# A change to a kernel

A Trainium2 kernel in raw Bass. Each change is traced through the code before it is run; then its result is given, and at the end why.

## The inputs

The reference program's inputs, by name, type and shape:

~~~text
x: float32 [12500, 128]
src: int32 [212500]
dst: int32 [212500]
edge_weight: float32 [212500]
L0_gnn_W1: float32 [128, 64]
L0_gnn_a_src1: float32 [64]
L0_gnn_a_dst1: float32 [64]
L0_gnn_b1: float32 [64]
L0_gnn_W2: float32 [64, 128]
L0_gnn_a_src2: float32 [128]
L0_gnn_a_dst2: float32 [128]
L0_gnn_b2: float32 [128]
L1_gnn_Wq: float32 [128, 128]
L1_gnn_bq: float32 [128]
L1_gnn_Wk: float32 [128, 128]
L1_gnn_bk: float32 [128]
L1_gnn_Wv: float32 [128, 128]
L1_gnn_bv: float32 [128]
L1_gnn_Wskip: float32 [128, 128]
L1_gnn_bskip: float32 [128]
L1_gnn_Wo: float32 [128, 128]
L1_gnn_bo: float32 [128]
L1_gnn_g1: float32 [128]
L1_gnn_b1: float32 [128]
L1_gnn_Wf1: float32 [128, 512]
L1_gnn_bf1: float32 [512]
L1_gnn_Wf2: float32 [512, 128]
L1_gnn_bf2: float32 [128]
L1_gnn_g2: float32 [128]
L1_gnn_b2: float32 [128]
L2_gnn_Wm: float32 [257, 128]
L2_gnn_bm: float32 [128]
L2_gnn_W1: float32 [256, 128]
L2_gnn_b1: float32 [128]
L2_gnn_W2: float32 [128, 128]
L2_gnn_b2: float32 [128]
~~~

## The kernel

This version passes the check below. Parts that the changes do not touch are left out, as marked.

~~~python
import concourse.bass as bass
from concourse import mybir
from contextlib import ExitStack
P = 128
# ... lines 5 to 10 stand in the diff
BANK = 512
BIG = 1e30
C_IN = 128
HID = 64
ROW1 = HID + 2
HEADS = 8
HD = C_IN // HEADS
# ... lines 18 to 20 left out
SLOPE = 0.2
# ... lines 22 to 37 left out
    where, at = {}, 0
# ... lines 39 to 42 left out
def build(nc, t, out):
    fp32, i32 = mybir.dt.float32, mybir.dt.int32
    ALU, ACT, AX = mybir.AluOpType, mybir.ActivationFunctionType, mybir.AxisListType
    DVE_ONLY, SP_ONLY = (mybir.EngineType.DVE,), (mybir.EngineType.SP,)
    ds = bass.ds
    N = t["x"].shape[0]
    E = t["src"].shape[0]
    NCH, NG = chunk_counts(E)
# ... lines 51 to 53 left out
    _, CONST = constants()
# ... lines 55 to 57 left out
        def __init__(self):
            super().__init__()
            phases[0] += 1
            self.number = phases[0]
            self.semaphores = []
# ... lines 63 to 76 left out
    def sbuf(ctx, name, shape, dt=fp32):
        return ctx.enter_context(nc.sbuf_tensor(f"{name}_{ctx.number}", list(shape), dt))
    def psum(ctx, name, shape):
        return ctx.enter_context(nc.psum_tensor(f"{name}_{ctx.number}", list(shape), fp32))
# ... lines 81 to 83 left out
    def wait(eng, semaphore, value):
        if not isinstance(value, int) or value > 0:
            eng.wait_ge(semaphore, value)
# ... lines 87 to 95 left out
    def groups_loop(eng, body):
        for g in range(NG):
            body(g, g % SLOTS)
# ... lines 99 to 106 left out
        def __init__(self, eng, semaphore, past=None):
            self.eng, self.semaphore, self.per_turn, self.past = eng, semaphore, 0, past
# ... lines 109 to 120 left out
        def link(self, instruction, apart=False):
            self.note(instruction)
            self.settle(apart)
    def uses(g, slot):
        return g // SLOTS if isinstance(g, int) else (g - slot) // SLOTS
# ... lines 126 to 132 left out
    table1 = dram("table1", (N, ROW1))
# ... lines 134 to 138 left out
    kv_rows = dram("kv_rows", (N, 2 * C_IN))
    h2_T = dram("h2_T", (C_IN, N))
    zs_rows = dram("zs_rows", (N, C_IN))
    h3_rows = dram("h3_rows", (N, C_IN))
# ... lines 143 to 148 left out
    src_idx = sbuf(whole, "src_idx", [P, NCH], i32)
    def const(name, rows=P, cols=None):
        at, n = CONST[name]
        return consts[0:rows, at:at + (cols or n)]
    ident, iota, ones = const("ident"), const("iota"), const("ones")
# ... lines 154 to 183 left out
        def __init__(self, ctx, name, s):
            self.stats = sbuf(ctx, f"{name}_stats{s}", [NT, 6])
            self.mean_var = sbuf(ctx, f"{name}_mean_var{s}", [NT, 2])
            self.std = sbuf(ctx, f"{name}_std{s}", [NT, 1])
            self.rstd = sbuf(ctx, f"{name}_rstd{s}", [NT, 1])
# ... lines 189 to 371 left out
                    def link(instruction):
                        done[0] += 1
                        instruction.then_inc(steps, 1)
                        dve.wait_ge(steps, done[0])
# ... lines 376 to 536 left out
                    def score(n):
                        wait(dve, src_ready, n - 1)
                        wait(dve, dst_turned, n - 1)
                        dve.wait_ge(parts_ready, n + 1)
                        nc.vector.tensor_reduce(scores[n % 2][:], parts[n % 2][:], axis=AX.X, op=ALU.add).then_inc(scores_ready, 1)
# ... lines 542 to 601 left out
        def __init__(self, ctx, name, eps):
            buffers = lambda n, *shape: [sbuf(ctx, f"{name}_{n}{m}", list(shape)) for m in range(2)]
            self.eps = eps
            self.stats = buffers("stats", NT, WIDE, 6)
            self.mean_var = buffers("mean_var", NT, WIDE, 2)
            self.std, self.rstd, self.shift = (buffers(n, NT, WIDE) for n in ("std", "rstd", "shift"))
            self.stats_ready, self.var_ready, self.std_ready, self.rstd_ready, self.shift_ready = (
                sem(ctx, f"{name}_{n}") for n in ("stats_ready", "var_ready", "std_ready", "rstd_ready", "shift_ready"))
# ... lines 610 to 620 left out
        def factors(self, dve, n, shift=True):
# ... lines 622 to 627 left out
        def act_scale(self, act, n, to, rows, kind=ACT.Identity):
# ... lines 629 to 822 left out
    class Softmax:
        def __init__(self, ctx, heads, begun):
            self.heads, self.rows, self.begun = heads, heads * G, begun
            H, R = self.heads, self.rows
# ... lines 827 to 832 left out
            self.last = sbuf(ctx, "last", [R, G])
            self.over_chunks = [sbuf(ctx, f"over_chunks{n}", [H, G + 1]) for n in range(SLOTS)]
            self.before = sbuf(ctx, "before", [R, 1])
            self.before_all = sbuf(ctx, "before_all", [R, G])
            self.expo = sbuf(ctx, "expo", [R, P + 1])
            self.exps = sbuf(ctx, "exps", [R, P + 1])
            self.scales = sbuf(ctx, "scales", [R, G])
            self.rescale = [sbuf(ctx, f"rescale{n}", [P, G]) for n in range(SLOTS)]
            self.turned = psum(ctx, "turned", [R, P])
            self.small = psum(ctx, "small", [P, 3 * G + R])
            if heads == 1:
                self.pick_chunk, self.pick_head = const("ident", R, G), const("ones", R, 1)
                self.pick_row, self.pick_feature = const("ones", 1, R), const("ones", R, P)
            else:
                self.pick_chunk, self.pick_head = const("chunk_of_row"), const("head_of_row")
                self.pick_row, self.pick_feature = const("row_of_head", H), const("feature_of_row")
            names = ("score_ready", "turned_ready", "last_ready", "by_head", "running", "by_row",
                     "shifted", "exps_ready", "scales_ready", "by_edge", "weights_ready")
            (self.score_ready, self.turned_ready, self.last_ready, self.by_head, self.running,
             self.by_row, self.shifted, self.exps_ready, self.scales_ready, self.by_edge,
             self.weights_ready) = (sem(ctx, n) for n in names)
            self.structure_in = [sem(ctx, f"structure_in{n}") for n in range(SLOTS)]
            self.LOADS = 3
        def load(self, sp, g, slot):
# ... lines 857 to 862 left out
            sp.dma_start(self.one[slot][:], over_partitions(one_seg[ds(g * G, G)], H)).then_inc(mine, 16)
# ... lines 864 to 867 left out
        def dve_last(self, dve, chain, g, slot):
            dve.wait_ge(self.structure_in[slot], (uses(g, slot) + 1) * (16 * self.LOADS))
            dve.wait_ge(self.turned_ready, g + 1)
            chain.link(nc.vector.tensor_tensor_scan(self.run_max[:], self.start[slot][:], self.turned[:], -BIG, ALU.add, ALU.max))
            nc.vector.tensor_scalar(self.last[:], self.pick_chunk, self.run_max[:, P - 1:P], None, ALU.mult).then_inc(self.last_ready, 1)
        def dve_running(self, dve, chain, g, slot):
            H, before = self.heads, self.over_chunks[(slot - 1) % SLOTS]
            now = self.over_chunks[slot]
            nc.vector.tensor_copy(now[:, 0:1], before[:, G:G + 1])
            dve.wait_ge(self.by_head, g + 1)
            nc.vector.tensor_tensor_scan(now[:, 1:G + 1], self.one[slot][:], self.small[0:H, 0:G], before[:, G:G + 1], ALU.add, ALU.max).then_inc(self.running, 1)
# ... lines 879 to 895 left out
        def dve_shift(self, dve, chain, g, slot):
            self.dve_before(dve, chain, g)
            self.dve_pick_before(chain)
            self.dve_maxima(chain, slot)
            self.dve_shifts(chain, slot)
            self.dve_exponents(chain)
        def dve_scales(self, dve, g):
            dve.wait_ge(self.exps_ready, g + 1)
            nc.vector.tensor_scalar(self.scales[:], self.pick_chunk, self.exps[:, P:P + 1], None, ALU.mult).then_inc(self.scales_ready, 1)
        def pe_turn(self, pe, g):
            pe.wait_ge(self.begun, 1)
            pe.wait_ge(self.score_ready, g + 1)
            nc.tensor.transpose(self.turned[:], self.score[:], ident).then_inc(self.turned_ready, 1)
        def pe_by_head(self, pe, g):
            pe.wait_ge(self.begun, 1)
            pe.wait_ge(self.last_ready, g + 1)
            nc.tensor.matmul(self.small[0:self.heads, 0:G], self.pick_head, self.last[:], start=True, stop=True).then_inc(self.by_head, 1)
        def pe_by_row(self, pe, g, slot):
            pe.wait_ge(self.begun, 1)
            pe.wait_ge(self.running, g + 1)
            nc.tensor.matmul(self.small[0:self.rows, G:2 * G], self.pick_row, self.over_chunks[slot][:, 0:G], start=True, stop=True).then_inc(self.by_row, 1)
        def pe_by_edge(self, pe, g):
            R = self.rows
            pe.wait_ge(self.begun, 1)
            pe.wait_ge(self.exps_ready, g + 1)
            nc.tensor.transpose(self.small[:, 3 * G:3 * G + R], self.exps[:, 0:P], ident[0:R, 0:R])
            pe.wait_ge(self.begun, 1)
            pe.wait_ge(self.scales_ready, g + 1)
            nc.tensor.matmul(self.small[:, 2 * G:3 * G], self.pick_feature, self.scales[:], start=True, stop=True).then_inc(self.by_edge, 1)
        def act_exp(self, act, g):
            act.wait_ge(self.shifted, g + 1)
            nc.scalar.activation(self.exps[:], self.expo[:], ACT.Exp).then_inc(self.exps_ready, 1)
        def edge_weights(self):
# ... lines 929 to 948 stand in the diff
            skip_runtime_bounds_check_because="a dst, or N for padding")
# ... lines 950 to 959 stand in the diff
            weight = [sbuf(ctx, f"weight{n}", [P, G]) for n in range(SLOTS)]
            dst_score = [sbuf(ctx, f"dst_score{n}", [P, G]) for n in range(SLOTS)]
            picked = sbuf(ctx, "picked", [P, 2, P])
            raw_score = sbuf(ctx, "raw_score", [P, G])
            minus = [sbuf(ctx, f"minus{n}", [P, G]) for n in range(SLOTS)]
            hot = [sbuf(ctx, f"hot{j}", [P, QUAD, P]) for j in range(QUADS)]
            pad_weight = sbuf(ctx, "pad_weight", [1, EP - E])
            copied = sem(ctx, "copied")
            window = psum(ctx, "window", [P, QUADS, QUAD, P])
# ... lines 969 to 975 stand in the diff
                    sp.dma_start(local[:], dst_local).then_inc(fixed_in, 16)
                    sp.dma_start(copies[:], last_local).then_inc(fixed_in, 16)
                    sp.dma_start(base[:], win_base.rearrange("(a c) -> a c", a=1)).then_inc(fixed_in, 16)
                    if first:
# ... lines 980 to 982 left out
                    def body(g, slot):
                        sm.load(sp, g, slot)
                        if first:
                            ap = chunk_starts(g)
                            by_head = bass.AP(ap.tensor, ap.offset, [list(ap.ap[0]), [0, HEADS], list(ap.ap[1])])
                            sp.dma_start(seg_start[ds(g * G, G), :, :], by_head).then_inc(copied, 16)
                    groups_loop(sp, body)
                    if first:
# ... lines 991 to 997 stand in the diff
                    if first:
                        nc.vector.memset(pad_weight[:], 0.0)
# ... lines 1000 to 1004 left out
                    nc.vector.tensor_scalar(copies[:], copies[:], 0.0, 1.0, ALU.is_ge, ALU.add).then_inc(begun, 1)
                    dve.wait_ge(begun, 2)
                    def pick(c, k, slot, at):
                        return nc.vector.scalar_tensor_tensor(
                            picked[:, k % 2, :], iota, local[:, ds(c, 1)], acc[:, 1, ds(at, P)],
                            ALU.is_equal, ALU.mult, accum_out=dst_score[slot][:, k:k + 1])
                    done = [0]
                    def pick_first(c0, slot):
                        for q in range(0, G, 4):
                            at = load_bases(base, c0 + q, 4, DVE_ONLY)
                            for k in range(q, q + 4):
# ... lines 1016 to 1080 stand in the diff
                            k = j * QUAD + n
# ... lines 1082 to 1129 stand in the diff
            BASES = 6
            base = sbuf(ctx, "base", [1, BASES * G], i32)
            base_in = [sem(ctx, f"base_in{n}") for n in range(BASES)]
            q_win = [sbuf(ctx, f"q_win{n}", [P, QUAD, C_IN]) for n in range(2)]
            hot_T = [sbuf(ctx, f"hot_T{n}", [P, QUAD, P]) for n in range(2)]
            hot_T_ps = psum(ctx, "hot_T_ps", [P, QUAD, P])
            q_edge = psum(ctx, "q_edge", [P, QUAD, C_IN])
            window = psum(ctx, "window", [P, QUAD, PAIR, 2 * P])
            local_in = [sem(ctx, f"local_in{n}") for n in range(SLOTS)]
            q_win_in = [sem(ctx, f"q_win_in{n}") for n in range(2)]
            steps, distance, hot_ready, hot_T_turned, hot_T_ready, q_expanded, multiplied = (
                sem(ctx, n) for n in ("steps", "distance", "hot_ready", "hot_T_turned", "hot_T_ready",
                                      "q_expanded", "multiplied"))
            v_weighted, summed, added = (sem(ctx, n) for n in ("v_weighted", "summed", "added"))
            last_weights = sem(ctx, "last_weights")
            there = lambda g: not isinstance(g, int) or 0 <= g < NG
            def quad(g, slot, j):
                return g + j // QUADS, (slot + j // QUADS) % SLOTS, j % QUADS
            with nc.Block() as block:
                @block.sync
                def _(sp):
# ... lines 1151 to 1156 left out
                    def load_group(g, slot):
                        wait(sp, hot_ready, (g - SLOTS + 1) * QUADS)
                        sp.wait_ge(begun, 1)
                        sp.dma_start(local[slot][:], dst_local[:, ds(g * G, G)]).then_inc(local_in[slot], 16)
                        sm.load(sp, g, slot)
                    def load_q(g, j):
# ... lines 1163 to 1165 left out
                        for k in range(QUAD):
                            sp.dma_start(q_win[j % 2][:, k, :], q_rows[ds(at[k], P), :]).then_inc(q_win_in[j % 2], 16)
                    def body(g, slot):
                        load_group(g, slot)
                        if g + 2 < NG:
                            load_base(g + 2)
                        if not isinstance(g, int) or g >= 1:
                            load_q(g - 1, 1)
                            load_q(g - 1, 2)
                            load_q(g - 1, 3)
                        load_q(g, 0)
                    groups_loop(sp, body)
                    for j in range(1, QUADS):
# ... lines 1179 to 1185 stand in the diff
                    sm.dve_begin().then_inc(begun, 1)
# ... lines 1187 to 1198 stand in the diff
                            out_.rearrange("e (c h) -> e c h", h=HEADS),
                            k_rows.rearrange("e c (h d) -> e c h d", d=HD), axis=AX.X, op=ALU.add)
                        if j == QUADS - 1:
                            last.then_inc(sm.score_ready, 1)
                    def add(g, slot, j, n, at):
                        k = j * QUAD + n
                        if k % PAIR == 0:
                            dve.wait_ge(summed, g * PAIRS + (k // PAIR + 1))
                        wait(dve, added, g * G + k)
                        win = acc[:, :, ds(at[n], P)]
                        nc.vector.scalar_tensor_tensor(
                            win, win, sm.rescale[slot][:, k:k + 1],
# ... lines 1211 to 1217 stand in the diff
                        before = (slot - 1) % SLOTS
                        if there(g):
                            chain.turn(g)
                        for j in range(QUADS):
                            ahead, adding = quad(g, slot, j + 2), quad(g - 1, before, j - 1)
# ... lines 1223 to 1227 left out
                            if there(adding[0]):
                                dve.wait_ge(base_in[adding[0] % BASES], 16 * (adding[0] // BASES + 1))
# ... lines 1230 to 1266 left out
                def _(act):
# ... lines 1268 to 1293 left out
                    def body(g, slot):
                        behind = (slot + 1) % SLOTS
                        for j in range(QUADS):
                            ahead = quad(g, slot, j + 3)
# ... lines 1298 to 1312 left out
                def _(pe):
                    pe.wait_ge(begun, 1)
                    def turn_hot(g, slot, j):
                        wait(pe, hot_T_ready, g * QUADS + j)
                        pe.wait_ge(hot_ready, g * QUADS + (j + 1))
# ... lines 1318 to 1327 left out
                    def sum_window(g, slot, j, n):
                        k = j * QUAD + n
                        pe.wait_ge(v_weighted, g * QUADS + (k // QUAD + 1))
                        if k % PAIR == 0:
# ... lines 1332 to 1338 stand in the diff
                    for j in range(3):
                        turn_hot(0, 0, j)
                        expand_q(0, j)
                    def body(g, slot):
                        for j in range(QUADS):
                            ahead = quad(g, slot, j + 3)
                            behind, now = quad(g - 1, (slot - 1) % SLOTS, j - 1), quad(g - 1, (slot - 1) % SLOTS, j)
# ... lines 1346 to 1673 left out
    def load_edges(sp, g, slot, local, local_from, local_in, one_hots):
        wait(sp, one_hots, (g - SLOTS + 1) * QUADS)
        sp.dma_start(local[slot][:], local_from[:, ds(g * G, G)]).then_inc(local_in[slot], 16)
    def one_hots(out_, at):
# ... lines 1678 to 1686 stand in the diff
            w_edge = sbuf(ctx, "w_edge", [1, C_IN])
            base = sbuf(ctx, "base", [1, NCH], i32)
            run_max = [sbuf(ctx, f"run_max{j}", [C_IN, QUAD * P]) for j in range(QUADS)]
            max_rows = [sbuf(ctx, f"max_rows{n}", [P, QUAD, C_IN]) for n in range(2)]
            hot = [sbuf(ctx, f"hot{j}", [P, QUAD, P]) for j in range(QUADS)]
            message = [psum(ctx, f"message{n}", [C_IN, QUAD * P]) for n in range(2)]
            turned = [psum(ctx, f"turned{n}", [P, QUAD, C_IN]) for n in range(2)]
            window = psum(ctx, "window", [C_IN, QUADS, QUAD, P])
            fixed_in = sem(ctx, "fixed_in")
            local_in, start_in = ([sem(ctx, f"{n}{m}") for m in range(SLOTS)] for n in ("local_in", "start_in"))
            messages, scanned, turned_ready, max_ready, hot_ready, summed, added = (
                sem(ctx, n) for n in ("messages", "scanned", "turned_ready", "max_ready", "hot_ready", "summed", "added"))
            BACK = 4
            def steps(eng, step):
                def quad(g, slot, j):
                    return (g + j // QUADS, (slot + j // QUADS) % SLOTS, j % QUADS)
                def body(g, slot):
                    for j in range(QUADS):
                        there = lambda back: not isinstance(g, int) or 0 <= g * QUADS + j - back < NG * QUADS
                        if not isinstance(g, int) or g * QUADS + j < NG * QUADS + BACK:
                            step(*(quad(g, slot, j - back) if there(back) else None for back in range(BACK + 1)))
                groups_loop(eng, body)
                body(NG, NG % SLOTS)
            with nc.Block() as block:
                @block.sync
                def _(sp):
                    sp.dma_start(base[:], win_base.rearrange("(a c) -> a c", a=1)).then_inc(fixed_in, 16)
                    sp.dma_start(w_edge[:], t["L2_gnn_Wm"][2 * C_IN:2 * C_IN + 1, :]).then_inc(fixed_in, 16)
                    def body(g, slot):
                        load_edges(sp, g, slot, last_at, last_local, local_in, hot_ready)
                        wait(sp, scanned, (g - SLOTS + 1) * QUADS)
                        edges = ds(g * GE, GE)
                        sp.dma_start(start[slot][:], over_partitions(start_row[edges], P)).then_inc(start_in[slot], 16)
                        sp.dma_start(edge_w[slot][:], over_partitions(weight_row[edges], 1)).then_inc(start_in[slot], 16)
# ... lines 1721 to 1727 stand in the diff
                    nc.vector.memset(acc[:, 0, :], 0.0).then_inc(begun, 1)
                    dve.wait_ge(begun, 2)
                    dve.wait_ge(fixed_in, 32)
                    def step(now, one_back, two_back, three_back, four_back):
                        if now:
                            g, slot, j = now
                            if j == 0:
                                dve.wait_ge(start_in[slot], (uses(g, slot) + 1) * 32)
                            dve.wait_ge(messages, g * QUADS + (j + 1))
# ... lines 1737 to 1741 left out
                        if two_back:
                            g, slot, j = two_back
                            if j == 0:
                                dve.wait_ge(local_in[slot], (uses(g, slot) + 1) * 16)
                            wait(dve, summed, (g - 1) * QUADS + (j + 1))
                            one_hots(hot[j][:], last_at[slot][:, j * QUAD:(j + 1) * QUAD]).then_inc(hot_ready, 1)
                        if four_back:
# ... lines 1749 to 1751 left out
                            for k in range(QUAD):
                                wait(dve, added, g * G + (j * QUAD + k))
                                win = acc[:, 0, ds(at[k], P)]
# ... lines 1755 to 1757 left out
                def _(act):
                    def step(now, one_back, two_back, three_back, four_back):
                        if two_back:
                            g, slot, j = two_back
                            act.wait_ge(turned_ready, g * QUADS + (j + 1))
                            wait(act, summed, g * QUADS + (j - 1))
# ... lines 1764 to 1766 left out
                def _(pe):
                    pe.wait_ge(begun, 1)
                    pe.wait_ge(fixed_in, 32)
                    def step(now, one_back, two_back, three_back, four_back):
                        if now:
                            g, slot, j = now
                            if j == 0:
                                pe.wait_ge(start_in[slot], (uses(g, slot) + 1) * 32)
# ... lines 1775 to 1783 stand in the diff
                            g, slot, j = two_back
                            wait(pe, max_ready, g * QUADS + (j - 1))
                            pe.wait_ge(scanned, g * QUADS + (j + 1))
                            for k in range(QUAD):
                                last = nc.tensor.transpose(turned[j % 2][:, k, :], run_max[j][:, k * P:(k + 1) * P], ident)
                            last.then_inc(turned_ready, 1)
                        if three_back:
                            g, slot, j = three_back
                            pe.wait_ge(max_ready, g * QUADS + (j + 1))
                            pe.wait_ge(hot_ready, g * QUADS + (j + 1))
                            wait(pe, added, (g - 1) * G + (j + 1) * QUAD)
                            for k in range(QUAD):
                                last = nc.tensor.matmul(window[:, j, k, :], max_rows[j % 2][:, k, :], hot[j][:, k, :], start=True, stop=True)
                            last.then_inc(summed, 1)
                    steps(pe, step)
    def nodes_fifth():
        TURNS = N // TURN
        with Phase() as ctx:
# ... lines 1802 to 1821 left out
            with nc.Block() as block:
# ... lines 1823 to 1892 left out
                def _(act):
# ... lines 1894 to 1899 left out
                    def scale(n):
# ... lines 1901 to 1910 left out
                def _(pe):
# ... lines 1912 to 1927 left out
                    for k in range(-1, TURNS + 1):
# ... lines 1929 to 1933 left out
                            hidden_layer(k)
                        if there(k - 1):
# ... lines 1936 to 1944 stand in the diff
            window = psum(ctx, "window", [C_IN, QUADS, QUAD, P])
            count = psum(ctx, "count", [1, QUADS, QUAD, P])
            fixed_in = sem(ctx, "fixed_in")
            local_in = [sem(ctx, f"local_in{m}") for m in range(SLOTS)]
            hot_ready, summed, added = (sem(ctx, n) for n in ("hot_ready", "summed", "added"))
            with nc.Block() as block:
                @block.sync
                def _(sp):
                    sp.dma_start(base[:], win_base.rearrange("(a c) -> a c", a=1)).then_inc(fixed_in, 16)
# ... lines 1954 to 1960 stand in the diff
                    nc.vector.memset(acc[0:1, 1, :], 0.0).then_inc(begun, 1)
                    dve.wait_ge(begun, 2)
                    dve.wait_ge(fixed_in, 16)
                    def hots(g, slot, j):
                        if j == 0:
                            dve.wait_ge(local_in[slot], (uses(g, slot) + 1) * 16)
                        wait(dve, summed, (g - 1) * QUADS + (j + 1))
                        one_hots(hot[j][:], local[slot][:, j * QUAD:(j + 1) * QUAD]).then_inc(hot_ready, 1)
                    def adds(g, slot, j):
                        at = load_bases(base, g * G + j * QUAD, QUAD, DVE_ONLY)
                        dve.wait_ge(summed, g * QUADS + (j + 1))
                        for n in range(QUAD):
                            k = j * QUAD + n
                            win = acc[:, 0, ds(at[n], P)]
                            wait(dve, added, 2 * (g * G + k) - 1)
                            nc.vector.tensor_tensor(win, win, window[:, j, n, :], ALU.add).then_inc(added, 1)
                            win = acc[0:1, 1, ds(at[n], P)]
                            wait(dve, added, 2 * (g * G + k))
                            nc.vector.tensor_tensor(win, win, count[:, j, n, :], ALU.add).then_inc(added, 1)
                    def quad(g, slot, j):
# ... lines 1981 to 1984 left out
                    def body(g, slot):
                        for j in range(QUADS):
                            ahead, behind = quad(g, slot, j + 2), quad(g, slot, j - 1)
                            if there(ahead[0]):
                                hots(*ahead)
                            if there(behind[0]):
                                adds(*behind)
                    groups_loop(dve, body)
                    adds(NG - 1, (NG - 1) % SLOTS, QUADS - 1)
                @block.tensor
                def _(pe):
# ... lines 1996 to 2006 stand in the diff
        TURNS = N // TURN
        with Phase() as ctx:
            buffers = lambda name, n, *shape: [sbuf(ctx, f"{name}{m}", list(shape)) for m in range(n)]
            x, xn = (buffers(n, 4, NT, WIDE, C_IN) for n in ("x", "xn"))
            rcount = buffers("rcount", 3, NT, WIDE)
            sums_ps = [psum(ctx, f"sums_ps{m}", [P, WIDE, C_IN]) for m in range(3)]
# ... lines 2013 to 2086 left out
~~~

## The check

Each version is built for the chip and then run in the instruction-level simulator with its race detector on. The run must end, and the outputs must be finite and agree with the reference within bounds. A version can fail by a data race, a semaphore race, a deadlock, NaN or inf, wrong values, a read of memory that it has not written, or a refusal by the build. The simulator fills memory that was never written with NaN and refuses most reads of bytes that still belong to an earlier tile.

## Change 1, to the kernel above

~~~diff
--- before.py
+++ after.py
@@ -5,6 +5,7 @@
 G = 16
 GE = G * P
 SLOTS = 3
+RING = 6
 QUAD = 4
 QUADS = G // QUAD
 NT = 125
@@ -929,20 +930,27 @@
             return self.small[:, 3 * G:3 * G + self.rows]
         def chunk_scales(self):
             return self.small[:, 2 * G:3 * G]
-    rows_in = [[nc.alloc_semaphore(f"rows_in{n}_{j}") for j in range(QUADS)] for n in range(SLOTS)]
-    passes = [-1]
-    def gathered(g, slot):
-        fills = len(range(slot, NG, SLOTS))
-        return (uses(g, slot) + passes[0] * fills) * (16 * QUAD)
-    def pool_gathers(pool, used, per_group, table, rows):
-        for g in range(NG):
-            slot = g % SLOTS
-            for k in range(G):
-                if k % QUAD == 0:
-                    wait(pool, used, (g - SLOTS) * per_group + (k // QUAD + 1) * per_group // QUADS)
-                pool.indirect_dma_start(out=rows[slot][:, k, :], out_offset=None, in_=table[:, :],
-                                        in_offset=bass.IndirectOffsetOnAxis(ap=src_idx[:, g * G + k:g * G + k + 1], axis=0)
-                                        ).then_inc(rows_in[slot][k // QUAD], 16)
+    rows_in = [[nc.alloc_semaphore(f"rows_in{n}_{j}") for j in range(QUADS)] for n in range(RING)]
+    fills = [0] * RING
+    class Gathers:
+        def __init__(self, rows):
+            self.rows, self.before = rows, list(fills)
+            for slot in range(len(rows)):
+                fills[slot] += len(range(slot, NG, len(rows)))
+        def of(self, g):
+            return self.rows[g % len(self.rows)]
+        def landed(self, eng, g, j):
+            slot = g % len(self.rows)
+            eng.wait_ge(rows_in[slot][j], (self.before[slot] + g // len(self.rows) + 1) * (16 * QUAD))
+        def run(self, pool, used, per_group, table):
+            for g in range(NG):
+                slot = g % len(self.rows)
+                for k in range(G):
+                    if k % QUAD == 0:
+                        wait(pool, used, (g - len(self.rows)) * per_group + (k // QUAD + 1) * per_group // QUADS)
+                    pool.indirect_dma_start(out=self.rows[slot][:, k, :], out_offset=None, in_=table[:, :],
+                                            in_offset=bass.IndirectOffsetOnAxis(ap=src_idx[:, g * G + k:g * G + k + 1], axis=0)
+                                            ).then_inc(rows_in[slot][k // QUAD], 16)
     def load_bases(base, c, n, engines):
         _, values = nc.values_load_multi_w_load_instructions(
             base[0:1, ds(c, n)], engines=engines, min_val=0, max_val=N,
@@ -950,10 +958,9 @@
         return values
     def edges_gat(first):
         with Phase() as ctx:
-            passes[0] += 1
             begun = sem(ctx, "begun")
             sm = Softmax(ctx, 1, begun)
-            rows = [sbuf(ctx, f"rows{n}", [P, G, ROW1]) for n in range(SLOTS)]
+            gathers = Gathers([sbuf(ctx, f"rows{n}", [P, G, ROW1]) for n in range(RING)])
             local = sbuf(ctx, "local", [P, NCH])
             copies = sbuf(ctx, "copies", [P, NCH])
             base = sbuf(ctx, "base", [1, NCH], i32)
@@ -969,7 +976,8 @@
             fixed_in = sem(ctx, "fixed_in")
             first, steps = sem(ctx, "first"), sem(ctx, "steps")
             distance, hot_ready, summed, added = (sem(ctx, n) for n in ("distance", "hot_ready", "summed", "added"))
-            AFTER = {1: "score", 3: "last", 5: "running", 7: "shift", 11: "scales", 14: "weights"}
+            SUMS_BEHIND, ADDS_BEHIND = G + 3 * QUAD, 2 * G
+            inside = lambda c: 0 <= c < NCH
             with nc.Block() as block:
                 @block.sync
                 def _(sp):
@@ -991,7 +999,7 @@
                         sp.wait_ge(copied, 16 * (2 + NG))
                 @block.gpsimd
                 def _(pool):
-                    pool_gathers(pool, summed, QUADS, table1, rows)
+                    gathers.run(pool, summed, QUADS, table1)
                 @block.vector
                 def _(dve):
                     chain = Chain(dve, steps)
@@ -1016,65 +1024,70 @@
                                 done[0] += 1
                                 pick(c0 + k, k, slot, at[k - q]).then_inc(first, 1)
                                 dve.wait_ge(first, done[0])
-                    def add(g, slot, k, at):
+                    def add(c, at):
+                        g, k = divmod(c, G)
                         if k % QUAD == 0:
-                            dve.wait_ge(summed, g * QUADS + (k // QUAD + 1))
-                        wait(dve, added, g * G + k)
+                            dve.wait_ge(summed, c // QUAD + 1)
+                        wait(dve, added, c)
                         win = acc[0:ROW1, 0, ds(at, P)]
-                        nc.vector.scalar_tensor_tensor(win, win, sm.rescale[slot][0:ROW1, k:k + 1], window[0:ROW1, k // QUAD, k % QUAD, :],
+                        nc.vector.scalar_tensor_tensor(win, win, sm.rescale[g % SLOTS][0:ROW1, k:k + 1], window[0:ROW1, k // QUAD, k % QUAD, :],
                                                        ALU.mult, ALU.add).then_inc(added, 1)
-                    def body(g, slot, scores=True, sums=True):
-                        behind = (slot + 1) % SLOTS
+                    def score(g):
+                        for j in range(QUADS):
+                            gathers.landed(dve, g, j)
+                        chain.link(nc.vector.tensor_tensor(raw_score[:], gathers.of(g)[:, :, HID], dst_score[g % SLOTS][:], ALU.add))
+                        nc.vector.scalar_tensor_tensor(sm.score[:], raw_score[:], SLOPE, raw_score[:], ALU.mult, ALU.max).then_inc(sm.score_ready, 1)
+                    def weights(g):
+                        slot, twice = g % SLOTS, copies[:, ds(g * G, G)]
+                        dve.wait_ge(sm.by_edge, g + 1)
+                        nc.vector.tensor_tensor(weight[slot][:], sm.edge_weights(), twice, ALU.mult)
+                        nc.vector.scalar_tensor_tensor(minus[slot][:], sm.edge_weights(), -1.0, twice, ALU.mult, ALU.mult)
+                        nc.vector.tensor_copy(sm.rescale[slot][:], sm.chunk_scales()).then_inc(sm.weights_ready, 1)
+                    pick_first(0, 0)
+                    pick_first(G, 1)
+                    for g in range(NG + 2):
+                        slot = g % SLOTS
+                        scores, scaled = g < NG, 1 <= g <= NG
+                        picks = 1 <= g < NG - 1
                         if scores:
                             chain.turn(g)
                         for k in range(G):
-                            adding = (g - 1, (slot - 1) % SLOTS, k - QUAD) if k >= QUAD else (g - 2, (slot - 2) % SLOTS, k + G - QUAD)
-                            adds = not isinstance(g, int) or 0 <= adding[0] < NG
-                            if adds and k % QUAD == 0:
-                                at = load_bases(base, adding[0] * G + adding[2], QUAD, DVE_ONLY)
-                            if scores and sums and not (isinstance(g, int) and g == NG - 1):
+                            c = g * G + k - ADDS_BEHIND
+                            if inside(c) and k % QUAD == 0:
+                                at = load_bases(base, c, QUAD, DVE_ONLY)
+                            if picks:
                                 if k % 4 == 0:
-                                    ahead = load_bases(base, g * G + (k + G), 4, DVE_ONLY)
-                                pick(g * G + (k + G), k, behind, ahead[k % 4])
-                            if adds:
-                                add(*adding, at[k % QUAD])
-                            if scores and k in AFTER:
-                                what = AFTER[k]
-                                if what == "score":
-                                    for j in range(QUADS):
-                                        dve.wait_ge(rows_in[slot][j], gathered(g, slot) + 16 * QUAD)
-                                    chain.link(nc.vector.tensor_tensor(raw_score[:], rows[slot][:, :, HID], dst_score[slot][:], ALU.add))
-                                    nc.vector.scalar_tensor_tensor(sm.score[:], raw_score[:], SLOPE, raw_score[:], ALU.mult, ALU.max).then_inc(sm.score_ready, 1)
-                                elif what == "last":
-                                    sm.dve_last(dve, chain, g, slot)
-                                elif what == "running":
-                                    sm.dve_running(dve, chain, g, slot)
-                                elif what == "shift":
-                                    sm.dve_shift(dve, chain, g, slot)
-                                elif what == "scales":
-                                    sm.dve_scales(dve, g)
-                                else:
-                                    dve.wait_ge(sm.by_edge, g + 1)
-                                    twice = copies[:, ds(g * G, G)]
-                                    nc.vector.tensor_tensor(weight[slot][:], sm.edge_weights(), twice, ALU.mult)
-                                    nc.vector.scalar_tensor_tensor(minus[slot][:], sm.edge_weights(), -1.0, twice, ALU.mult, ALU.mult)
-                                    nc.vector.tensor_copy(sm.rescale[slot][:], sm.chunk_scales()).then_inc(sm.weights_ready, 1)
-                    pick_first(0, 0)
-                    pick_first(G, 1)
-                    groups_loop(dve, lambda g, slot: body(g, slot, sums=not (isinstance(g, int) and g == 0)))
-                    body(NG, NG % SLOTS, scores=False)
-                    at = load_bases(base, NG * G - QUAD, QUAD, DVE_ONLY)
-                    for n in range(QUAD):
-                        add(NG - 1, (NG - 1) % SLOTS, G - QUAD + n, at[n])
+                                    ahead = load_bases(base, (g + 1) * G + k, 4, DVE_ONLY)
+                                picking = pick((g + 1) * G + k, k, (slot + 1) % SLOTS, ahead[k % 4])
+                                if not inside(c):
+                                    done[0] += 1
+                                    picking.then_inc(first, 1)
+                                    dve.wait_ge(first, done[0])
+                            if inside(c):
+                                add(c, at[k % QUAD])
+                            if scores and k == 1:
+                                score(g)
+                            if scaled and k == 3:
+                                sm.dve_scales(dve, g - 1)
+                            if scores and k == 5:
+                                sm.dve_last(dve, chain, g, slot)
+                            if scaled and k == 7:
+                                weights(g - 1)
+                            if scores and k == 9:
+                                sm.dve_running(dve, chain, g, slot)
+                            if scores and k == 13:
+                                sm.dve_shift(dve, chain, g, slot)
                 @block.scalar
                 def _(act):
                     act.wait_ge(fixed_in, 48)
-                    def one_hot(g, slot, j):
-                        wait(act, summed, (g - 1) * QUADS + (j + 1))
+                    def one_hot(quad):
+                        g, j = divmod(quad, QUADS)
+                        slot = g % SLOTS
+                        wait(act, summed, quad - QUADS + 1)
                         for n in range(QUAD):
-                            last = nc.scalar.activation(hot[j][:, n, :], iota, ACT.Abs, bias=local[:, ds(g * G + (j * QUAD + n), 1)], scale=-1.0)
+                            last = nc.scalar.activation(hot[j][:, n, :], iota, ACT.Abs, bias=local[:, ds(quad * QUAD + n, 1)], scale=-1.0)
                         last.then_inc(distance, 1)
-                        act.wait_ge(distance, g * QUADS + (j + 1))
+                        act.wait_ge(distance, quad + 1)
                         if j == 0:
                             act.wait_ge(sm.weights_ready, g + 1)
                         for n in range(QUAD):
@@ -1082,48 +1095,43 @@
                             last = nc.scalar.activation(hot[j][:, n, :], hot[j][:, n, :], ACT.Relu,
                                                         bias=weight[slot][:, k:k + 1], scale=minus[slot][:, k:k + 1])
                         last.then_inc(hot_ready, 1)
-                    def body(g, slot, scores=True, sums=True):
+                    for g in range(NG + 2):
+                        if 1 <= g <= NG:
+                            sm.act_exp(act, g - 1)
                         for j in range(QUADS):
-                            if sums:
-                                one_hot(g - 1, (slot - 1) % SLOTS, j)
-                            if scores and j == 2:
-                                sm.act_exp(act, g)
-                    groups_loop(act, lambda g, slot: body(g, slot, sums=not (isinstance(g, int) and g == 0)))
-                    body(NG, NG % SLOTS, scores=False)
+                            quad = g * QUADS + j + 1 - SUMS_BEHIND // QUAD
+                            if inside(quad * QUAD):
+                                one_hot(quad)
                 @block.tensor
                 def _(pe):
                     pe.wait_ge(begun, 1)
-                    def body(g, slot, scores=True, sums=True):
-                        before = (slot - 1) % SLOTS
+                    for g in range(NG + 2):
+                        scores, scaled = g < NG, 1 <= g <= NG
                         for k in range(G):
-                            if sums:
-                                j = k // QUAD
-                                if k % QUAD == 0:
-                                    pe.wait_ge(hot_ready, g * QUADS + (j - QUADS + 1))
-                                    wait(pe, added, g * G + (j + 1) * QUAD - 2 * G)
-                                last = nc.tensor.matmul(window[0:ROW1, j, k % QUAD, :], rows[before][:, k, :], hot[j][:, k % QUAD, :], start=True, stop=True)
-                                if k % QUAD == QUAD - 1:
+                            c = g * G + k - SUMS_BEHIND
+                            if inside(c):
+                                quad, n = divmod(c, QUAD)
+                                if n == 0:
+                                    pe.wait_ge(hot_ready, quad + 1)
+                                    wait(pe, added, (quad - QUADS + 1) * QUAD)
+                                last = nc.tensor.matmul(window[0:ROW1, quad % QUADS, n, :], gathers.of(c // G)[:, c % G, :], hot[quad % QUADS][:, n, :], start=True, stop=True)
+                                if n == QUAD - 1:
                                     last.then_inc(summed, 1)
-                            if scores and k in AFTER:
-                                what = AFTER[k]
-                                if what == "score":
-                                    sm.pe_turn(pe, g)
-                                elif what == "last":
-                                    sm.pe_by_head(pe, g)
-                                elif what == "running":
-                                    sm.pe_by_row(pe, g, slot)
-                                elif what == "scales":
-                                    sm.pe_by_edge(pe, g)
-                    groups_loop(pe, lambda g, slot: body(g, slot, sums=not (isinstance(g, int) and g == 0)))
-                    body(NG, NG % SLOTS, scores=False)
+                            if scores and k == 2:
+                                sm.pe_turn(pe, g)
+                            if scaled and k == 4:
+                                sm.pe_by_edge(pe, g - 1)
+                            if scores and k == 6:
+                                sm.pe_by_head(pe, g)
+                            if scores and k == 10:
+                                sm.pe_by_row(pe, g, g % SLOTS)
     def edges_transformer():
         PAIR = 2
         PAIRS = G // PAIR
         with Phase() as ctx:
-            passes[0] += 1
             begun = sem(ctx, "begun")
             sm = Softmax(ctx, HEADS, begun)
-            rows = [sbuf(ctx, f"rows{n}", [P, G, 2 * C_IN]) for n in range(SLOTS)]
+            gathers = Gathers([sbuf(ctx, f"rows{n}", [P, G, 2 * C_IN]) for n in range(SLOTS)])
             hot = [sbuf(ctx, f"hot{n}", [P, G, P]) for n in range(SLOTS)]
             local = [sbuf(ctx, f"local{n}", [P, G]) for n in range(SLOTS)]
             weight = sbuf(ctx, "weight", [P, G, HD, HEADS])
@@ -1179,7 +1187,7 @@
                         load_q(NG - 1, j)
                 @block.gpsimd
                 def _(pool):
-                    pool_gathers(pool, summed, PAIRS, kv_rows, rows)
+                    gathers.run(pool, summed, PAIRS, kv_rows)
                 @block.vector
                 def _(dve):
                     chain = Chain(dve, steps)
@@ -1187,12 +1195,12 @@
                     nc.vector.memset(acc[:], 0.0).then_inc(begun, 1)
                     dve.wait_ge(begun, 2)
                     def multiply(g, slot, j):
-                        k_rows = rows[slot][:, j * QUAD:(j + 1) * QUAD, 0:C_IN]
+                        k_rows = gathers.of(g)[:, j * QUAD:(j + 1) * QUAD, 0:C_IN]
                         dve.wait_ge(q_expanded, g * QUADS + (j + 1))
-                        dve.wait_ge(rows_in[slot][j], gathered(g, slot) + 16 * QUAD)
+                        gathers.landed(dve, g, j)
                         nc.vector.tensor_tensor(k_rows, k_rows, q_edge[:], ALU.mult).then_inc(multiplied, 1)
                     def score(g, slot, j):
-                        k_rows = rows[slot][:, j * QUAD:(j + 1) * QUAD, 0:C_IN]
+                        k_rows = gathers.of(g)[:, j * QUAD:(j + 1) * QUAD, 0:C_IN]
                         dve.wait_ge(multiplied, g * QUADS + (j + 1))
                         out_ = sm.score[:, j * QUAD * HEADS:(j + 1) * QUAD * HEADS]
                         last = nc.vector.tensor_reduce(
@@ -1211,7 +1219,7 @@
                             window[:, k // PAIR % QUAD, k % PAIR, :].rearrange("f (a n) -> f a n", a=2),
                             ALU.mult, ALU.add).then_inc(added, 1)
                     def weigh(g, slot, j):
-                        v_rows = rows[slot][:, j * QUAD:(j + 1) * QUAD, C_IN:2 * C_IN].rearrange("e c (d h) -> e c d h", h=HEADS)
+                        v_rows = gathers.of(g)[:, j * QUAD:(j + 1) * QUAD, C_IN:2 * C_IN].rearrange("e c (d h) -> e c d h", h=HEADS)
                         w = weight[:, j * QUAD:(j + 1) * QUAD, :, :]
                         nc.vector.tensor_tensor(v_rows, v_rows, w, ALU.mult).then_inc(v_weighted, 1)
                     def body(g, slot):
@@ -1332,7 +1340,7 @@
                             wait(pe, added, g * G + (k - QUAD * PAIR + PAIR))
                         w = weight[:, k, :, :].rearrange("e d h -> e (d h)")
                         to = window[:, k // PAIR % QUAD, k % PAIR, :]
-                        nc.tensor.matmul(to[:, 0:P], rows[slot][:, k, C_IN:2 * C_IN], hot[slot][:, k, :], start=True, stop=True)
+                        nc.tensor.matmul(to[:, 0:P], gathers.of(g)[:, k, C_IN:2 * C_IN], hot[slot][:, k, :], start=True, stop=True)
                         last = nc.tensor.matmul(to[:, P:2 * P], w, hot[slot][:, k, :], start=True, stop=True)
                         if k % PAIR == PAIR - 1:
                             last.then_inc(summed, 1)
@@ -1678,9 +1686,8 @@
         return nc.vector.tensor_tensor(out_, spread(iota, [0, QUAD], [1, P]), spread(at, [1, QUAD], [0, P]), ALU.is_equal)
     def edges_max():
         with Phase() as ctx:
-            passes[0] += 1
             begun = sem(ctx, "begun")
-            rows = [sbuf(ctx, f"rows{n}", [P, G, C_IN]) for n in range(SLOTS)]
+            gathers = Gathers([sbuf(ctx, f"rows{n}", [P, G, C_IN]) for n in range(SLOTS)])
             last_at = [sbuf(ctx, f"last_at{n}", [P, G]) for n in range(SLOTS)]
             start = [sbuf(ctx, f"start{n}", [P, GE]) for n in range(SLOTS)]
             edge_w = [sbuf(ctx, f"edge_w{n}", [1, GE]) for n in range(SLOTS)]
@@ -1721,7 +1728,7 @@
                     groups_loop(sp, body)
                 @block.gpsimd
                 def _(pool):
-                    pool_gathers(pool, messages, QUADS, zs_rows, rows)
+                    gathers.run(pool, messages, QUADS, zs_rows)
                 @block.vector
                 def _(dve):
                     nc.vector.memset(run_max[QUADS - 1][:, QUAD * P - 1:QUAD * P], -BIG).then_inc(begun, 1)
@@ -1775,9 +1782,9 @@
                             pe.wait_ge(begun, 1)
                             wait(pe, scanned, g * QUADS + (j - 1))
                             nc.tensor.matmul(message[j % 2][:], w_edge[:], edge_w[slot][:, j * QUAD * P:(j + 1) * QUAD * P], start=True, stop=False)
-                            pe.wait_ge(rows_in[slot][j], gathered(g, slot) + 16 * QUAD)
+                            gathers.landed(pe, g, j)
                             for k in range(QUAD):
-                                last = nc.tensor.matmul(message[j % 2][:, k * P:(k + 1) * P], rows[slot][:, j * QUAD + k, :], ident,
+                                last = nc.tensor.matmul(message[j % 2][:, k * P:(k + 1) * P], gathers.of(g)[:, j * QUAD + k, :], ident,
                                                         start=False, stop=k == QUAD - 1)
                             last.then_inc(messages, 1)
                         if two_back:
@@ -1936,9 +1943,8 @@
                             update(k - 1)
     def edges_mean():
         with Phase() as ctx:
-            passes[0] += 1
             begun = sem(ctx, "begun")
-            rows = [sbuf(ctx, f"rows{n}", [P, G, C_IN]) for n in range(SLOTS)]
+            gathers = Gathers([sbuf(ctx, f"rows{n}", [P, G, C_IN]) for n in range(SLOTS)])
             local = [sbuf(ctx, f"local{n}", [P, G]) for n in range(SLOTS)]
             base = sbuf(ctx, "base", [1, NCH], i32)
             hot = [sbuf(ctx, f"hot{j}", [P, QUAD, P]) for j in range(QUADS)]
@@ -1954,7 +1960,7 @@
                     groups_loop(sp, lambda g, slot: load_edges(sp, g, slot, local, dst_local, local_in, hot_ready))
                 @block.gpsimd
                 def _(pool):
-                    pool_gathers(pool, summed, QUADS, h3_rows, rows)
+                    gathers.run(pool, summed, QUADS, h3_rows)
                 @block.vector
                 def _(dve):
                     nc.vector.memset(acc[:, 0, :], 0.0).then_inc(begun, 1)
@@ -1996,11 +2002,11 @@
                     pe.wait_ge(begun, 1)
                     def body(g, slot):
                         for j in range(QUADS):
-                            pe.wait_ge(rows_in[slot][j], gathered(g, slot) + 16 * QUAD)
+                            gathers.landed(pe, g, j)
                             pe.wait_ge(hot_ready, g * QUADS + (j + 1))
                             wait(pe, added, 2 * ((g - 1) * G + (j + 1) * QUAD))
                             for n in range(QUAD):
-                                nc.tensor.matmul(window[:, j, n, :], rows[slot][:, j * QUAD + n, :], hot[j][:, n, :], start=True, stop=True)
+                                nc.tensor.matmul(window[:, j, n, :], gathers.of(g)[:, j * QUAD + n, :], hot[j][:, n, :], start=True, stop=True)
                             nc.tensor.matmul(count[:, j, :, :], ones[:, 0:1], hot[j][:], start=True, stop=True).then_inc(summed, 1)
                     groups_loop(pe, body)
     def nodes_last():
~~~

### Trace

1. Hunks in order.
- `RING = 6` is new.
- `rows_in` grows from 3x4 to 6x4 semaphores. `passes` and `gathered` become class `Gathers` with `fills`, `before`, `landed` and `run`.
- `edges_gat`: `rows` goes from 3 to 6 buffers of [P,16,66], and `AFTER` is replaced by `SUMS_BEHIND = 28`, `ADDS_BEHIND = 32` and `inside`.
- `edges_gat`, pool: `gathers.run(pool, summed, QUADS, table1)`.
- `edges_gat`, vector: adds, picks and softmax steps are reordered. `scales` and `weights` of group g-1 move into turn g.
- `edges_gat`, scalar: `one_hot(quad)`, with `act_exp(g-1)` heading turn g.
- `edges_gat`, tensor: window sums 28 chunks behind, `pe_by_edge(g-1)` at k=4, `pe_by_head(g)` at k=6, `pe_by_row(g)` at k=10.
- Transformer, max and mean: the same 3-slot gathers through `Gathers`.

2. Gather counts. In the first GAT pass `before` is all 0 and slot s gains len(range(s,NG,6)). `landed` for g=0 waits for 64, and for g=6 for 128. The second pass starts from `list(fills)`, taken before its own update. A 3-slot phase adds only to slots 0..2, and reads only those. Four DMAs share one semaphore, and every wait asks for all 64 of the fill. A refill waits for `summed >= (g-6)*4+j+1`. For g=6, j=0 that is 1, the sum of quad 0. No partial fill can meet a wait. Counts close.

3. Does the refill overtake the DVE's read of column HID? Sum quad 0 of group g-6 needs `hot_ready`, which needs `weights_ready`. That follows `score(g-6)` on the DVE queue and through the PE/ACT handshakes. Closed by `act.wait_ge(sm.weights_ready, g + 1)`.

4. Space and semaphores. The growth is 3*4224 = 12672 B per partition in GAT. GAT rows are then 25344 B and its one-hots 8192 B. The transformer phase has 49152 B of rows and 24576 B of one-hots in the same kernel. The GAT total cannot be formed, but its large printed buffers stay well below the transformer's. Twelve more semaphores against the 256 on the core, of which some are reserved, leave no evident shortage, though the total is left out.

5. Deadlock check, middle turn g. DVE k=0 adds quad 4g-8, summed by PE in turn g-1 at k=12..15. DVE k=4 needs quad 4g-7 (PE k=0..3), k=8 needs 4g-6 (PE k=4..7), and k=12 needs 4g-5 (PE k=8..11).
PE k=2 needs score (DVE k=1), k=4 needs scales (DVE k=3), k=6 needs last (DVE k=5), and k=10 needs running (DVE k=9). DVE k=5 needs PE k=2, k=7 needs PE k=4, k=9 needs PE k=6, and k=13 needs PE k=10.
ACT runs `act_exp(g-1)`, then quads 4g-6..4g-3. Quad 4g-4 waits for `weights_ready >= g`, given at DVE k=7. PE wants that quad at k=12. No cycle.

6. Ends. At g=0 nothing is summed. At g=1, ACT makes quads 0 and 1, and PE starts c=0 at k=12. At g=2, DVE starts c=0. At g=NG+1, PE covers quads 4NG-3..4NG-1 and DVE adds 16NG-16..16NG-1. The totals match if NCH is 16*NG.

7. Window reuse. PE quad q waits for `added >= (q-3)*4`, so quad q-4 has been read. `window` gives each j 512 fp32, one bank. ACT rewrites `hot[j]` after `summed >= q-3`. Both close.

8. Picks. `pick_first` fills groups 0 and 1, and turns 1..NG-2 fill g+1, so all groups are covered. In turn 1, c is negative, and each pick is followed by `dve.wait_ge(first, done[0])`. From turn 2, `wait(dve, added, c)` means the preceding add, and the pick before it, have finished before the next add. Is `dst_score` fresh at `score(g+1)`? The add at k=0 waits for the add after the last pick. Closed.

9. Single softmax buffers. `expo` is rewritten by shift(g) at k=13, after `exps_ready >= g` at k=3. `exps` is rewritten by `act_exp(g)` after shift(g), which follows the `by_edge >= g` wait. `scales` is rewritten after that same wait. `weight[slot]` of g-1 replaces g-4, whose adds finished in turn g-2. The last `rescale` readers finished too. All closed. `Chain` is largely left out, but its linked steps keep their order inside a turn.

10. The `small` bank. `small` is [P, 64] fp32, 256 B, so a single bank. `pe_by_head(g)` writes columns 0:16 on partition 0. `weights(g-1)` reads columns 32:64 on all partitions, through `sm.edge_weights()` (twice) and `sm.chunk_scales()`.
Before the change, DVE ran weights(g) at k=14 and `dve_last(g+1)` afterwards. By_head(g+1) waited for `last_ready`, so it started after those reads.
Now DVE runs `dve_last(g)` at k=5 and `weights(g-1)` at k=7. What holds by_head(g) until those reads finish?

11. Take g=1. PE passes by_edge(0), then `pe.wait_ge(self.last_ready, g + 1)` with value 2, met at DVE k=5. DVE then does the picks and reaches `dve.wait_ge(sm.by_edge, 1)`, met by PE k=4, before by_head. Neither wait orders by_head(1) against the three reads.
Take g=5. PE's window wait at k=4 is `hot_ready >= 15`, for quad 14 of group 3, which needs only weights(3), not weights(4). Its `added >= 44` is older still. There is no wait at PE k=5 or k=6 that covers weights(4). The pair stays unordered each turn.

12. Do the disjoint columns save it? The Trainium skill's PSUM page says a TensorE write and a VectorE read of one bank and 32-partition quadrant collide even at disjoint columns, and advises guarding by bank x quadrant. Partition 0 lies in the quadrant the DVE reads. The bytes never overlap, so values would survive a checker that looks only at bytes.

13. Other uses of `small`. By_row(g) waits for running(g), which follows weights(g-1). By_edge(g-1) waits for exps of g-1, after shift(g-1). The running read is bracketed by by_head and by_row. `turned` is rewritten only after score(g), beyond last(g-1). Only the by_head/weights pair is open.

14. Weighing. Counts, ring reuse, deadlock order and the other buffers close on printed lines. The one fault found is the unordered PE write in `small` beside DVE reads of the same bank and quadrant, on every turn from 1 to NG-1. A bank-level detector would meet it in the first GAT phase. What stays uncertain is whether it fires when the bytes are disjoint and the accesses may miss each other in time. The forecast is a PSUM bank conflict.

Verdict before the run: it fails with a data race (chance of passing: 42 in 100).

### Result

The version failed with a data race.

~~~text
PsumBankConflict: PSUM bank conflict (core 0): DVE READ(small_3) and the earlier PE WRITE(small_3) both use PSUM bank 1, partitions 0-31, and nothing orders them: the earlier instruction is PE instruction #273 and engine DVE is only synchronized with PE instructions through #272.
Prior Instruction I-44861 :  PE Matmult wait:S[last_ready_3]>=2 out=[dt.float32@small_3_set:[[64, 1], [1, 16]]] in=[dt.float32@last_3_set:[[16, 16], [1, 16]], dt.float32@consts_1_set+256:[[792, 16], [1, 1]]] start_tensor_calc=True stop_tensor_calc=True tile_size=(32, 32) tile_position=(0, 0)  update:S[by_head_3]++1
Current Instruction I-7907 : DVE TensorTensor wait:S[by_edge_3]>=1 out=[dt.float32@weight0_3_set:[[16, 128], [1, 16]]] in=[dt.float32@small_3_set+48:[[64, 128], [1, 16]], dt.float32@copies_3_set:[[1664, 128], [1, 16]]] op=AluOpType.mult 
~~~

## Trying a fix

Steps 10 and 11 name it: PE #273, waiting `last_ready_3` >= 2, is by_head(1); the DVE read at `small_3+48`, waiting `by_edge_3` >= 1, is weights(0). DVE knows PE only through #272. A `weights_ready` wait before by_head supplies the order and keeps the new schedule.

~~~diff
--- before.py
+++ after.py
@@ -1123,4 +1123,5 @@
                                 sm.pe_by_edge(pe, g - 1)
                             if scores and k == 6:
+                                wait(pe, sm.weights_ready, g)
                                 sm.pe_by_head(pe, g)
                             if scores and k == 10:
~~~

The count g is raised by the last read of weights(g-1), so by_head(g) follows all three reads; g=0 needs no wait. DVE reaches k=7 with only by_edge(g-1) from PE k=4 and quad 4g-7 from PE k=0..3, so no cycle forms. DVE k=8 and k=9 need PE only afterwards. By_row and by_edge are already ordered. The left-out softmax and `Chain` lines remain the main risk of a hidden second fault. Chance of passing: 84 in 100.

The patched version passed the check.

The run confirms that `wait(pe, sm.weights_ready, g)` cures the fault: by_head(g) now follows the three reads. It gives up the overlap of by_head(g) with weights(g-1). The patched version was not run on a chip.

The forecast's "with only by_edge(g-1)" is false: DVE before k=7 also waits for `turned_ready` from PE k=2, `exps_ready` from ACT and `structure_in`. PE's k=2 precedes the new wait, so `turned_ready` closes no cycle. The loads behind `structure_in` are partly on left-out lines; the run ended without a deadlock.

## Why change 1 failed

Disjoint columns do not excuse the pair. By the Trainium skill's PSUM page, two engines have to be ordered by bank and 32-partition quadrant, not by address, and the check applies the same kind of rule.

Before the change, weights(g) at k = 14 preceded `dve_last(g + 1)` on the DVE queue, so the `last_ready` that by_head(g + 1) waited for also covered these reads.

By the skill page, a chip whose accesses overlap in time raises `PSUM_COLLISION` and can return wrong data. Whether these two would overlap was not tried on a chip.

The trace in hindsight. The forecast before the run was right. Steps 10 to 12 decided it: step 10 found the moved reads, step 11 showed that no wait covers them at g = 1, and step 12 applied the bank and quadrant rule to disjoint columns. The message settles step 14's doubt whether the check fires on disjoint bytes: it does.

Recounted, these numbers hold: 64 columns in `small`, quad 14 with `added >= 44` at g = 5, and 12672 B of growth. Step 4 rested on left-out totals, step 6 on NCH being 16*NG, and step 9 partly on the mostly left-out `Chain`. The wait on `by_row` that step 5 places at DVE k=13, and the increment of `shifted` that step 9 needs, lie in left-out helpers of `dve_shift`, so step 14's "close on printed lines" was too strong. The patched version's pass is consistent with their closures.

To carry over. When software pipelining moves reads of a PSUM tensor behind a later handshake, recheck for each access by another engine to the same bank and 32-partition quadrant, here a PE write, whether a wait still orders it against those reads, even where the columns are disjoint.
